# A change to a kernel

A Trainium2 kernel in raw Bass. Each change is traced through the code before it is run; then its result is given, and at the end why.

## The inputs

From the reference program:

~~~python
kernel_name = 'mk_seq_preln_d1_jaxref_r4_292138'
_drawn_inputs = setup_inputs
def setup_inputs(seed: int=0):
    np.random.seed(seed)
    _w = jnp.asarray
    def _L0_attn_setup():
        import jax, jax.numpy as jnp
        import numpy as np
        DIM = 256
        N_HEADS = 16
        HEAD_DIM = DIM // N_HEADS
        D_LATENT = 64
        B, T = (1, 1024)
        key = jax.random.key(seed)
        ks = jax.random.split(key, 6)
        s = 0.02
        return {'x': jax.random.normal(ks[0], (B, T, DIM), dtype=jnp.float32), 'W_DKV': jax.random.normal(ks[1], (DIM, D_LATENT), dtype=jnp.float32) * s, 'W_UK': jax.random.normal(ks[2], (D_LATENT, DIM), dtype=jnp.float32) * s, 'W_UV': jax.random.normal(ks[3], (D_LATENT, DIM), dtype=jnp.float32) * s, 'W_UQ': jax.random.normal(ks[4], (DIM, DIM), dtype=jnp.float32) * s, 'W_O': jax.random.normal(ks[5], (DIM, DIM), dtype=jnp.float32) * s}
    _L0_attn_in = _L0_attn_setup()
    def _L0_ffn_setup():
        import jax, jax.numpy as jnp
        import numpy as np
        D_MODEL = 256
        D_FF = 512
        NUM_EXPERTS = 8
        TOP_K = 2
        BATCH, SEQ = (2, 512)
        key = jax.random.key(seed)
        ks = jax.random.split(key, 5)
        s = 0.02
        x = jax.random.normal(ks[0], (BATCH, SEQ, D_MODEL), jnp.float32)
        Wr = jax.random.normal(ks[1], (D_MODEL, NUM_EXPERTS), jnp.float32) * s
        temp = jnp.ones((1,), jnp.float32)
        W1 = jax.random.normal(ks[2], (NUM_EXPERTS, D_MODEL, 2 * D_FF), jnp.float32) * s
        b1 = jnp.zeros((NUM_EXPERTS, 2 * D_FF), jnp.float32)
        W2 = jax.random.normal(ks[3], (NUM_EXPERTS, D_FF, D_MODEL), jnp.float32) * s
        b2 = jnp.zeros((NUM_EXPERTS, D_MODEL), jnp.float32)
        return {'x': x, 'Wr': Wr, 'temp': temp, 'W1': W1, 'b1': b1, 'W2': W2, 'b2': b2}
    _L0_ffn_in = _L0_ffn_setup()
    _d = {'L0_attn_x': _L0_attn_in['x'], 'L0_attn_W_DKV': _L0_attn_in['W_DKV'], 'L0_attn_W_UK': _L0_attn_in['W_UK'], 'L0_attn_W_UV': _L0_attn_in['W_UV'], 'L0_attn_W_UQ': _L0_attn_in['W_UQ'], 'L0_attn_W_O': _L0_attn_in['W_O'], 'L0_ffn_Wr': _L0_ffn_in['Wr'], 'L0_ffn_temp': _L0_ffn_in['temp'], 'L0_ffn_W1': _L0_ffn_in['W1'], 'L0_ffn_b1': _L0_ffn_in['b1'], 'L0_ffn_W2': _L0_ffn_in['W2'], 'L0_ffn_b2': _L0_ffn_in['b2']}
    _x0 = _d['L0_attn_x']
    _d['L0_attn_x'] = jax.random.normal(jax.random.fold_in(jax.random.key(seed), 1), (4, 1024, 256), dtype=_x0.dtype)
    del _x0
    return _d
def setup_inputs(seed=0):
    import zlib
    import numpy as np
    out = dict(_drawn_inputs(seed))
    spreads = {'L0_ffn_b1': (0.0, 0.8), 'L0_ffn_b2': (0.0, 0.8)}
    factors = {'L0_attn_W_DKV': 8.0,
     'L0_attn_W_UK': 8.0,
     'L0_attn_W_UV': 8.0,
     'L0_attn_W_UQ': 8.0,
     'L0_attn_W_O': 8.0,
     'L0_ffn_W1': 3.029,
     'L0_ffn_W2': 3.007}
    for name, (base, spread) in spreads.items():
        noise = np.random.default_rng([zlib.crc32(name.encode()), seed]).standard_normal(out[name].shape)
        drawn = base * np.exp(spread * noise) if base else spread * noise
        out[name] = jnp.asarray(drawn.astype(out[name].dtype))
    for name, factor in factors.items():
        out[name] = (out[name] * factor).astype(out[name].dtype)
    return out
~~~

## The kernel

This version passes the check below. Parts that the changes do not touch are left out, as marked.

~~~python
from contextlib import ExitStack
import concourse.bass as bass
from concourse import mybir
F32 = mybir.dt.float32
BF16 = mybir.dt.bfloat16
I32 = mybir.dt.int32
U32 = mybir.dt.uint32
ALU = mybir.AluOpType
ACT = mybir.ActivationFunctionType
AX = mybir.AxisListType
P = 128
BATCH, SEQ, D = 4, 1024, 256
NTOK = BATCH * SEQ
DC = D // P
LAT = 64
HEADS, HD = 16, 16
QUAD = 4
NQUAD = BATCH * HEADS // QUAD
CHUNK = 512
# ... lines 20 to 32 left out
def project_phase(nc, dram, x, w_dkv, w_uk, w_uv, w_uq):
    with ExitStack() as ctx:
        def sb(name, shape, dt=F32):
            return ctx.enter_context(nc.sbuf_tensor(name, shape, dt))
        def ps(name, shape, dt=F32):
            return ctx.enter_context(nc.psum_tensor(name, shape, dt))
        def sem(name):
            return ctx.enter_context(nc.semaphore(name))
        def pair(make, name, *rest):
            return [make(f"{name}{p}", *rest) for p in range(2)]
        ident = sb("a_ident", [P, P])
# ... lines 44 to 100 left out
        def _(pool):
            nc.gpsimd.memset(ident[:], 0.0).then_inc(ident0, 1)
# ... lines 103 to 111 left out
        def _(act):
            with act.Fori(0, NCHUNK // 2) as it:
                for p in range(2):
# ... lines 115 to 117 left out
                    nc.scalar.activation(xnT[:].rearrange("p c n -> p (c n)"), tv_ps[:],
                                         ACT.Copy).then_inc(xnT_ok, 1)
                    act.wait_ge(qk_ps_ok, it * 2 + p + 1)
                    act.wait_ge(part_out[p], (it + 1) * 32)
                    nc.scalar.activation(part[p][:, :, 0, :], qk_ps[:], ACT.Copy).then_inc(part1_ok, 1)
                    act.wait_ge(rest_ok, it * 2 + p + 2)
                    nc.scalar.activation(part[p][:, :, 1, :], rest[p][:], ACT.Copy).then_inc(part2_ok, 1)
                    act.wait_ge(part3_ok, it * 2 + p + 1)
                    for s, to in ((0, dram["q_parts"]), (1, dram["k_parts"])):
                        act.dma_start(to[:, :, :, bass.ds((it * 2 + p) * CHUNK, CHUNK)].rearrange(
                            "c g q n -> q c g n"), part[p][:, DC * s:DC * s + DC, :, :]).then_inc(part_out[p], 16)
# ... lines 129 to 135 left out
        def _(dve):
            for p in range(2):
                dve.sem_inc(x_free[p], 1)
                dve.sem_inc(part_out[p], 32)
                dve.sem_inc(v_st[p], 16)
            dve.sem_inc(rest_ok, 1)
            dve.sem_inc(v_ok, 1)
            with dve.Fori(0, NCHUNK // 2) as it:
                for p in range(2):
                    dve.wait_ge(x_ok[p], (it + 1) * 16)
                    dve.sem_inc(stats_turn, 1)
                    n = it * (2 * LN_STEPS) + p * LN_STEPS
                    for t in range(TPC):
                        last = nc.vector.bn_stats(stats[:, t, :], x_in[p][:, t, :])
                    last.then_inc(ln_chain, 1)
                    dve.wait_ge(ln_chain, n + 1)
                    dve.sem_inc(stats_turn, 1)
                    for t in range(TPC):
                        last = nc.vector.bn_aggr(mean_var[:, t, :], stats[:, t, :])
                    last.then_inc(ln_chain, 1)
                    dve.wait_ge(ln_chain, n + 2)
                    nc.vector.tensor_scalar(var_eps[:], mean_var[:, :, 1], EPS, None, ALU.add).then_inc(ln_chain, 1)
# ... lines 158 to 160 left out
                    nc.vector.tensor_tensor(newton[:], root[:], root[:], ALU.mult).then_inc(ln_chain, 1)
                    dve.wait_ge(ln_chain, n + 4)
                    nc.vector.tensor_tensor(newton[:], newton[:], var_eps[:], ALU.mult).then_inc(ln_chain, 1)
                    dve.wait_ge(ln_chain, n + 5)
                    nc.vector.tensor_scalar(newton[:], newton[:], -0.5, 1.5, ALU.mult, ALU.add).then_inc(ln_chain, 1)
                    dve.wait_ge(ln_chain, n + 6)
                    nc.vector.tensor_tensor(rstd[:], root[:], newton[:], ALU.mult).then_inc(ln_chain, 1)
                    dve.wait_ge(ln_chain, n + 7)
                    for t in range(TPC):
                        last = nc.vector.tensor_scalar(xn[p][:, t, :], x_in[p][:, t, :], mean_var[:, t, 0:1],
                                                       rstd[:, t:t + 1], ALU.subtract, ALU.mult)
                    last.then_inc(xn_ok[p], 1)
                    dve.wait_ge(xn_ok[p], it + 1)
                    dve.sem_inc(x_free[p], 1)
# ... lines 175 to 183 left out
        def _(pe):
            pe.wait_ge(ident_ok, 1)
            pe.wait_ge(w_in, 64)
            with pe.Fori(0, NCHUNK // 2) as it:
                for p in range(2):
                    pe.wait_ge(xn_ok[p], it + 1)
                    pe.wait_ge(v_ok, it * 2 + p + 1)
                    for c in range(DC):
                        for t in range(TPC):
                            last = nc.tensor.transpose(tv_ps[:, c * CHUNK + t * P:c * CHUNK + (t + 1) * P],
                                                       xn[p][:, t, c * P:(c + 1) * P], ident[:])
                    last.then_inc(xT_ps_ok, 1)
                    pe.wait_ge(xnT_ok, it * 2 + p + 1)
                    for c in range(DC):
                        last = nc.tensor.matmul(ckv_ps[0:LAT, :], wdkv[:, c, :], xnT[:, c, :], start=(c == 0),
                                                stop=(c == DC - 1))
                    last.then_inc(ckv_ps_ok, 1)
                    pe.wait_ge(rest_ok, it * 2 + p + 1)
                    for m in range(DC):
                        for c in range(DC):
                            nc.tensor.matmul(qk_ps[:, m, :], wuq[:, c, m * P:(m + 1) * P], xnT[:, c, :],
                                             start=(c == 0), stop=(c == DC - 1))
                    pe.wait_ge(ckvT_ok, it * 2 + p + 1)
                    for m in range(DC):
                        last = nc.tensor.matmul(qk_ps[:, DC + m, :], wuk[:, m * P:(m + 1) * P], ckvT[:],
                                                start=True, stop=True)
                    last.then_inc(qk_ps_ok, 1)
                    for t in range(TPC):
                        last = nc.tensor.matmul(tv_ps[:, t * D:(t + 1) * D], ckvT[:, t * P:(t + 1) * P], wuv[:],
                                                start=True, stop=True)
                    last.then_inc(v_ps_ok, 1)
HALF = 512
PER_HALF = HALF // P
UNITS = QT + PER_HALF
def prob_unit(u):
# ... lines 219 to 221 left out
    first = max(0, (j - PER_HALF) * P)
    return j, 1, first, HALF - first, j >= PER_HALF
# ... lines 224 to 231 left out
def attention_phase(nc, dram):
# ... lines 233 to 238 left out
    with ExitStack() as ctx:
        def sb(name, shape, dt=F32):
            return ctx.enter_context(nc.sbuf_tensor(name, shape, dt))
        def ps(name, shape, dt=F32):
            return ctx.enter_context(nc.psum_tensor(name, shape, dt))
        def sem(name):
            return ctx.enter_context(nc.semaphore(name))
        def several(make, n, name, *rest):
            return [make(f"{name}{p}", *rest) for p in range(n)]
        ident = sb("b_ident", [P, P], BF16)
# ... lines 249 to 275 left out
        rows_ok = sem("b_rows_ok")
# ... lines 277 to 285 left out
        def _(sp):
            def load(g):
                b, w = divmod(g, RING)
                if g >= RING:
                    sp.wait_ge(prob_sc_ok, PER_QUAD * (g - RING + 1))
                for stack, parts, order in ((q_st[w], dram["q_parts"], Q_PART), (k_st[w], dram["k_parts"], K_PART)):
                    c, first = divmod(w * QUAD * HD, P)
                    for row, g3 in enumerate(order):
                        sp.dma_start(stack[row * HD:(row + 1) * HD, :, :],
                                     parts[c, g3, first:first + QUAD * HD, b * SEQ:(b + 1) * SEQ].rearrange(
                                         "(h r) n -> r h n", h=QUAD)).then_inc(
                            stack_ok[w], 16)
                if g >= 2:
                    sp.wait_ge(v_aug_ok, g - 1)
                sp.dma_start(v_in[g % 2][:], dram["v"].rearrange("(b t p) d -> b p t d", b=BATCH, p=P)[
                    b, :, :, w * QUAD * HD:(w + 1) * QUAD * HD]).then_inc(v_in_ok[g % 2], 16)
            def store(g):
                sp.wait_ge(acc_out[1], g + 1)
                sp.dma_start(dram["ctx"][g], ctx_out[g % 2][:]).then_inc(ctx_st[g % 2], 16)
            load(0)
            for s in range(-2, NQUAD + 1):
                if s + 3 < NQUAD:
                    load(s + 3)
                if s >= 1:
                    store(s - 1)
                if 0 <= s + 1 < NQUAD:
                    g = s + 1
                    sp.wait_ge(rows_ok, g + 1)
# ... lines 314 to 319 left out
        def _(pool):
            for n, t in enumerate((ident, mask_max, mask_prob)):
                nc.gpsimd.memset(t[:], 0.0).then_inc(const0, 1)
            pool.wait_ge(const0, 3)
            nc.gpsimd.affine_select(out=ident[:], in_=ident[:], compare_op=ALU.not_equal, fill=1.0, base=0,
# ... lines 325 to 366 left out
        def _(act):
            def acc_copy(g, half):
# ... lines 369 to 371 left out
                nc.scalar.activation(ctx_out[g % 2][:, half * HALF:(half + 1) * HALF], acc_ps[half][:],
                                     ACT.Copy).then_inc(acc_out[half], 1)
            def rows_copy(g):
# ... lines 375 to 377 left out
                nc.scalar.activation(max_rows[g % 2][:], rows_ps[:], ACT.Copy).then_inc(rows_ok, 1)
# ... lines 379 to 400 left out
        def _(pe):
            def max_scores(g, u, h):
# ... lines 403 to 412 left out
                if diagonal:
                    mm = nc.tensor.matmul(out[:, width - P:width], ident[:], mask_max[:], start=False, stop=True)
                mm.then_inc(max_sc_ok, 1)
            def prob_scores(g, u, h):
                j, half, first, width, diagonal = prob_unit(u)
# ... lines 418 to 423 left out
                q0 = half * HALF + first
                mm = nc.tensor.matmul(out[:, 0:width], k_st[g % RING][0:MAXROWS, h, j * P:(j + 1) * P],
                                      q_st[g % RING][0:MAXROWS, h, q0:q0 + width], start=True, stop=not diagonal)
                if diagonal:
                    mm = nc.tensor.matmul(out[:, 0:P], ident[:], mask_prob[:], start=False, stop=True)
                mm.then_inc(prob_sc_ok, 1)
            def products(unit):
                g, u = divmod(unit, UNITS)
                j, half, first, width, _ = prob_unit(u)
# ... lines 433 to 437 left out
                for h in range(QUAD):
                    mm = nc.tensor.matmul(acc_ps[half][32 * h:32 * h + 2 * HD, first:first + width],
# ... lines 440 to 443 left out
            def max_rows_transposed(g):
                pe.wait_ge(max_part_ok, g + 1)
                if g >= 1:
                    pe.wait_ge(rows_ok, g)
                nc.tensor.transpose(rows_ps[:], max_part[:].rearrange("p a n -> p (a n)"), ident[:]).then_inc(
# ... lines 449 to 452 left out
                for u in range(UNITS):
                    if u == 3 and 0 <= s + 1 < NQUAD:
                        max_rows_transposed(s + 1)
                    for h in range(QUAD):
                        if s + 2 < NQUAD:
                            max_scores(s + 2, u, h)
                        if s >= 0:
                            prob_scores(s, u, h)
                    unit = s * UNITS + u - LAG
                    if unit >= 0:
                        products(unit)
            for unit in range(NQUAD * UNITS - LAG, NQUAD * UNITS):
                products(unit)
EXPERTS, TOP, FF = 8, 2, 512
FC = FF // P
BT = SEQ // P
# ... lines 469 to 476 stand in the diff
    with ExitStack() as ctx:
        def sb(name, shape, dt=F32):
            return ctx.enter_context(nc.sbuf_tensor(name, shape, dt))
        w_sb = (sb("m_w1", [P, EXPERTS, DC, 2 * FF]), sb("m_w2", [P, EXPERTS, FC, D]))
        tile_expert = sb("m_tile_expert", [1, SLOT_TILES + 1], I32)
        tile_row = sb("m_tile_row", [1, SLOT_TILES + 1], I32)
        w_in = ctx.enter_context(nc.semaphore("m_w_in"))
        route_phase(nc, dram, x, w_o, w_r, temp, w1, w2, w_sb, w_in, tile_expert, tile_row, out)
        expert_phase(nc, dram, w_sb, w_in, b1, b2, tile_expert, tile_row, out)
def route_phase(nc, dram, x, w_o, w_r, temp, w1, w2, w_sb, w_in, tile_expert, tile_row, out):
    BIG = 3.0e38
    QUADS = HEADS // QUAD
    with ExitStack() as ctx:
        def sb(name, shape, dt=F32):
            return ctx.enter_context(nc.sbuf_tensor(name, shape, dt))
        def ps(name, shape, dt=F32):
            return ctx.enter_context(nc.psum_tensor(name, shape, dt))
        def sem(name):
            return ctx.enter_context(nc.semaphore(name))
        def pair(make, name, *rest):
            return [make(f"{name}{p}", *rest) for p in range(2)]
        ident = sb("c_ident", [P, P])
        wo = sb("c_wo", [P, DC, D])
        wr = sb("c_wr", [P, DC, EXPERTS])
# ... lines 501 to 503 left out
        x_in = sb("c_x_in", [P, BT, D])
        inv_den = pair(sb, "c_inv_den", [P, HEADS])
        heads = pair(sb, "c_heads", [P, D])
        headsT = pair(sb, "c_headsT", [P, D])
        x2 = sb("c_x2", [P, BT, D])
# ... lines 509 to 515 left out
        slot_row = [pair(sb, f"c_slot_row{p}_", [P, BT, ROW]) for p in range(2)]
        xnT = pair(sb, "c_xnT", [P, DC, P])
        tokens = [P, BT, EXPERTS]
# ... lines 519 to 530 left out
        slot = pair(sb, "r_slot", [P, TOP, BT], I32)
        token_f = sb("r_token_f", [P, BT])
        chosen = sb("r_chosen", [P, EXPERTS, BT], BF16)
        before = sb("r_before", [P, P], BF16)
        ones = sb("r_ones", [P, P], BF16)
        ones_row = sb("r_ones_row", [P, EXPERTS * BT])
        running = sb("r_running", [P, EXPERTS, BT])
        place = sb("r_place", [P, EXPERTS, BT])
        count = sb("r_count", [P, EXPERTS])
        start = sb("r_start", [P, EXPERTS])
        base = sb("r_base", [P, EXPERTS])
        region = sb("r_region", [P, EXPERTS])
        pad_row = sb("r_pad_row", [P, SPARE, ROW])
        pad_slot_f = sb("r_pad_slot_f", [P, EXPERTS])
        pad_slot = sb("r_pad_slot", [P, EXPERTS], I32)
        partition = sb("r_partition", [P, 1])
        count_i = sb("r_count_i", [P, EXPERTS], I32)
        tiles_i = sb("r_tiles_i", [P, EXPERTS], I32)
        tiles = sb("r_tiles", [P, EXPERTS])
        tiles_end = sb("r_tiles_end", [P, EXPERTS])
        jump = sb("r_jump", [P, EXPERTS])
        tile_index = sb("r_tile_index", [P, SLOT_TILES + 1, EXPERTS])
        passed = sb("r_passed", [P, SLOT_TILES + 1, EXPERTS])
        tile_f = sb("r_tile_f", [P, SLOT_TILES + 1])
        rows_ps = pair(ps, "c_rows_ps", [P, QUADS, P])
        headsT_ps = pair(ps, "c_headsT_ps", [P, D])
        proj_ps = ps("c_proj_ps", [P, D])
        xnT_ps = pair(ps, "c_xnT_ps", [P, D])
        router_ps = ps("c_router_ps", [P, 3, EXPERTS * BT])
# ... lines 560 to 567 left out
        rows_ok = sem("c_rows_ok")
# ... lines 569 to 575 left out
        step = sem("c_step")
# ... lines 577 to 595 left out
        def _(sp):
# ... lines 597 to 599 left out
            for b in range(BATCH):
                if b:
                    sp.wait_ge(rows_ok, b * BT)
                sp.dma_start(ctx_in[:], dram["ctx"][b * QUADS:(b + 1) * QUADS, :, :].rearrange(
# ... lines 604 to 617 left out
            sp.dma_start(out[NTOK:OUT_ROWS, :], pad_row[:, 0, 0:D]).then_inc(spare_st, 16)
            sp.dma_start(dram["rows"][EXPERTS * REGION:EXPERTS * REGION + SPARE * P, :].rearrange(
# ... lines 620 to 623 left out
        def _(pool):
            nc.gpsimd.memset(ident[:], 0.0).then_inc(zeroed, 1)
# ... lines 626 to 628 left out
            nc.gpsimd.affine_select(out=ident[:], in_=ident[:], compare_op=ALU.not_equal, fill=1.0, base=0,
# ... lines 630 to 632 left out
            for tile, pattern, base0, by in ((order, [[0, BT], [-1, EXPERTS]], EXPERTS, 0),
                                             (token_f, [[P, BT]], 0, 1),
                                             (tile_index, [[1, SLOT_TILES + 1], [0, EXPERTS]], 0, 0),
                                             (region, [[REGION, EXPERTS]], 0, 0),
# ... lines 637 to 639 left out
            nc.gpsimd.iota(pad_row[:, :, ROW_ID:ROW].bitcast(I32), [[0, SPARE], [0, 1]], base=NTOK,
                           channel_multiplier=1).then_inc(pad_row_ok, 1)
            for b in range(BATCH):
                pool.wait_ge(slot_ok, b + 1)
                pool.wait_ge(copy_ok, b + 1)
                for t in range(BT):
                    for k in range(TOP):
                        nc.gpsimd.indirect_dma_start(
                            out=dram["rows"], out_offset=bass.IndirectOffsetOnAxis(ap=slot[b % 2][:, k, t:t + 1], axis=0),
                            in_=slot_row[b % 2][k][:, t, :], in_offset=None).then_inc(scattered[b % 2], 16)
            pool.wait_ge(pad_row_ok, 1)
            pool.wait_ge(pad_slot_ok, 1)
            for e in range(EXPERTS):
                nc.gpsimd.indirect_dma_start(
                    out=dram["rows"], out_offset=bass.IndirectOffsetOnAxis(ap=pad_slot[:, e:e + 1], axis=0),
                    in_=pad_row[:, 0, :], in_offset=None).then_inc(padded, 16)
            for p in range(2):
                pool.wait_ge(scattered[p], 16 * TOP * BT * BATCH // 2)
            pool.wait_ge(padded, 16 * EXPERTS)
        @block.vector
        def _(dve):
            done = [0]
            def then(ins):
                done[0] += 1
                ins.then_inc(step, 1)
                dve.wait_ge(step, done[0])
            def wide(ap, n=EXPERTS):
                return ap.unsqueeze(2).to_broadcast([P, ap.shape[1], n])
            def normalise(b, t):
                n = b * BT + t
                view = rows_ps[t % 2][:].rearrange("p g (h s r) -> p (g h) s r", h=QUAD, s=2)
                dve.wait_ge(rows_ok, n + 1)
                nc.vector.reciprocal(inv_den[t % 2][:], view[:, :, 1, 0]).then_inc(inv_den_ok, 1)
                dve.wait_ge(inv_den_ok, n + 1)
                nc.vector.tensor_tensor(heads[t % 2][:].rearrange("p (h r) -> p h r", r=HD), view[:, :, 0, :],
                                        inv_den[t % 2][:].unsqueeze(2).to_broadcast([P, HEADS, HD]),
                                        ALU.mult).then_inc(heads_ok, 1)
            def residual(b, t):
# ... lines 678 to 682 left out
                nc.vector.tensor_tensor(x2[:, t, :], proj_ps[:], x_in[:, t, :], ALU.add).then_inc(x2_ok, 1)
            def layer_norm(b):
                dve.wait_ge(x2_ok, (b + 1) * BT)
                for t in range(BT):
                    last = nc.vector.bn_stats(stats[:, t, :], x2[:, t, :])
                then(last)
                for t in range(BT):
                    last = nc.vector.bn_aggr(mean_var[:, t, :], stats[:, t, :])
                then(last)
                then(nc.vector.tensor_scalar(var_eps[:], mean_var[:, :, 1], EPS, None, ALU.add))
                nc.vector.reciprocal(inv_var[:], var_eps[:]).then_inc(inv_var_ok, 1)
                dve.wait_ge(root_ok, b + 1)
                then(nc.vector.tensor_tensor(newton[:], root[:], root[:], ALU.mult))
                then(nc.vector.tensor_tensor(newton[:], newton[:], var_eps[:], ALU.mult))
                then(nc.vector.tensor_scalar(newton[:], newton[:], -0.5, 1.5, ALU.mult, ALU.add))
                then(nc.vector.tensor_tensor(rstd[:], root[:], newton[:], ALU.mult))
                if b >= 2:
                    dve.wait_ge(scattered[b % 2], 16 * TOP * BT * (b // 2))
                for t in range(BT):
                    last = nc.vector.tensor_scalar(slot_row[b % 2][0][:, t, 0:D], x2[:, t, :], mean_var[:, t, 0:1],
                                                   rstd[:, t:t + 1], ALU.subtract, ALU.mult)
                last.then_inc(xn_ok, 1)
            def route(b):
                rows = slot_row[b % 2]
                dve.wait_ge(logit_ps_ok, b + 1)
                then(nc.vector.tensor_scalar(logits[:], logit_ps, inv_temp[:, 0:1], None, ALU.mult))
                values = logits
                for k in range(TOP):
                    then(nc.vector.tensor_reduce(top[k][:], values[:], AX.X, ALU.max))
                    then(nc.vector.tensor_tensor(rank[:], values[:], wide(top[k][:]), ALU.is_equal))
                    then(nc.vector.tensor_tensor(rank[:], rank[:], order[:], ALU.mult))
                    then(nc.vector.tensor_reduce(key[:], rank[:], AX.X, ALU.max))
                    then(nc.vector.tensor_tensor(one_hot[k][:], order[:], wide(key[:]), ALU.is_equal))
                    if k == 0:
                        then(nc.vector.tensor_scalar(second[:], one_hot[0][:], -2 * (BIG / 2), BIG / 2, ALU.mult,
                                                     ALU.add))
                        then(nc.vector.tensor_tensor(second[:], second[:], logits[:], ALU.min))
                        values = second
                nc.vector.tensor_tensor(chosen[:].rearrange("p e t -> p t e"), one_hot[0][:], one_hot[1][:],
                                        ALU.add).then_inc(chosen_ok, 1)
                nc.vector.tensor_tensor(gap[:], top[1][:], top[0][:], ALU.subtract).then_inc(gap_ok, 1)
                then(nc.vector.tensor_tensor(base[:], region[:], start[:], ALU.add))
                dve.wait_ge(power_ok, b + 1)
                then(nc.vector.tensor_scalar(total[:], power[:], 1.0, None, ALU.add))
                then(nc.vector.reciprocal(total[:], total[:]))
                nc.vector.tensor_copy(rows[0][:, :, ROW_W], total[:])
                nc.vector.tensor_tensor(rows[1][:, :, ROW_W], power[:], total[:], ALU.mult)
                for k in range(TOP):
                    nc.vector.tensor_copy(rows[k][:, :, ROW_ID].bitcast(I32), token_f[:])
                then(nc.vector.tensor_scalar(token_f[:], token_f[:], float(SEQ), None, ALU.add))
                dve.wait_ge(counts_ok, b + 1)
                then(nc.vector.tensor_tensor_scan(running[:].rearrange("p e t -> p (e t)"), ones_row[:],
                                                  router_ps[:, 2, :], 0.0, ALU.mult, ALU.add))
# ... lines 736 to 738 left out
                then(nc.vector.tensor_tensor(place[:], place[:], wide(base[:], BT), ALU.add))
                then(nc.vector.tensor_tensor(place[:], place[:], prefix_ps, ALU.add))
                then(nc.vector.tensor_tensor(start[:], start[:], count[:], ALU.add))
                for k in range(TOP):
                    then(nc.vector.tensor_tensor(picked[:], one_hot[k][:], place[:].rearrange("p e t -> p t e"),
                                                 ALU.mult))
                    then(nc.vector.tensor_reduce(slot_f[:], picked[:], AX.X, ALU.add))
                    then(nc.vector.tensor_copy(slot[b % 2][:, k, :], slot_f[:]))
                dve.sem_inc(slot_ok, 1)
            def tables():
                then(nc.vector.tensor_tensor(pad_slot_f[:], region[:], start[:], ALU.add))
                then(nc.vector.tensor_scalar(pad_slot_f[:], pad_slot_f[:], partition[:, 0:1], None, ALU.add))
                then(nc.vector.tensor_copy(pad_slot[:], pad_slot_f[:]))
                dve.sem_inc(pad_slot_ok, 1)
                then(nc.vector.tensor_scalar(count_i[:], start[:], float(P - 1), None, ALU.add))
# ... lines 754 to 756 left out
                then(nc.vector.tensor_tensor_scan(tiles_end[:], ones_row[:, 0:EXPERTS], tiles[:], 0.0, ALU.mult,
                                                  ALU.add))
                then(nc.vector.tensor_scalar(jump[:], tiles[:], -float(P), float(REGION), ALU.mult, ALU.add))
                then(nc.vector.tensor_tensor(passed[:], tile_index[:],
                                             tiles_end[:].unsqueeze(1).to_broadcast([P, SLOT_TILES + 1, EXPERTS]),
                                             ALU.is_ge))
                then(nc.vector.tensor_reduce(tile_f[:], passed[:], AX.X, ALU.add))
                then(nc.vector.tensor_scalar(tile_expert[:], tile_f[0:1, :], float(EXPERTS - 1), None, ALU.min))
                then(nc.vector.tensor_tensor(passed[:], passed[:],
                                             jump[:].unsqueeze(1).to_broadcast([P, SLOT_TILES + 1, EXPERTS]),
                                             ALU.mult))
                then(nc.vector.tensor_reduce(tile_f[:], passed[:], AX.X, ALU.add))
                then(nc.vector.scalar_tensor_tensor(out=tile_row[:], in0=tile_index[0:1, :, 0], scalar=float(P),
                                                    in1=tile_f[0:1, :], op0=ALU.mult, op1=ALU.add))
            nc.vector.memset(ones[:], 1.0)
# ... lines 772 to 788 left out
        def _(act):
            for b in range(BATCH + 1):
                for t in range(BT):
                    if b:
                        act.wait_ge(xnT_ps_ok, (b - 1) * BT + t + 1)
                        nc.scalar.activation(xnT[t % 2][:].rearrange("p c n -> p (c n)"), xnT_ps[t % 2][:],
                                             ACT.Copy).then_inc(xnT_ok, 1)
                    if b < BATCH:
                        act.wait_ge(headsT_ps_ok, b * BT + t + 1)
                        nc.scalar.activation(headsT[t % 2][:], headsT_ps[t % 2][:], ACT.Copy).then_inc(headsT_ok, 1)
                if b < BATCH:
# ... lines 800 to 802 left out
                    nc.scalar.activation(slot_row[b % 2][1][:, :, 0:D], slot_row[b % 2][0][:, :, 0:D],
                                         ACT.Copy).then_inc(copy_ok, 1)
# ... lines 805 to 808 left out
        def _(pe):
            def rows(b, t):
# ... lines 811 to 813 left out
                for g in range(QUADS):
                    last = nc.tensor.transpose(rows_ps[t % 2][:, g, :], ctx_in[:, g, t * P:(t + 1) * P], ident[:])
                last.then_inc(rows_ok, 1)
            def turned(b, t):
# ... lines 818 to 821 left out
                for c in range(DC):
                    last = nc.tensor.transpose(headsT_ps[t % 2][:, c * P:(c + 1) * P],
                                               heads[t % 2][:, c * P:(c + 1) * P], ident[:])
                last.then_inc(headsT_ps_ok, 1)
            def project(b, t):
# ... lines 827 to 830 left out
                for c in range(DC):
                    last = nc.tensor.matmul(proj_ps[:], headsT[t % 2][:, c * P:(c + 1) * P], wo[:, c, :],
                                            start=(c == 0), stop=(c == DC - 1))
                last.then_inc(proj_ok, 1)
            def normal_turned(b, t):
# ... lines 836 to 840 left out
                for c in range(DC):
                    last = nc.tensor.transpose(xnT_ps[t % 2][:, c * P:(c + 1) * P],
                                               slot_row[b % 2][0][:, t, c * P:(c + 1) * P], ident[:])
                last.then_inc(xnT_ps_ok, 1)
            def router(b, t):
# ... lines 846 to 848 left out
                for c in range(DC):
                    last = nc.tensor.matmul(logit_ps[:, t, :], xnT[t % 2][:, c, :], wr[:, c, :],
                                            start=(c == 0), stop=(c == DC - 1))
                if t == BT - 1:
                    last.then_inc(logit_ps_ok, 1)
            def counts(b):
# ... lines 855 to 857 left out
                nc.tensor.matmul(router_ps[:, 2, :], ones[:], flat, start=True,
# ... lines 859 to 861 left out
            for b in range(BATCH + 1):
                if b < BATCH:
                    pe.wait_ge(ctx_in_ok, 16 * (b + 1))
                for t in range(BT + 2):
                    if b < BATCH and t < BT:
                        rows(b, t)
                    if b and t < BT:
                        normal_turned(b - 1, t)
                    if b < BATCH and 1 <= t <= BT:
                        turned(b, t - 1)
                    if b and 1 <= t <= BT:
                        router(b - 1, t - 1)
                    if b < BATCH and t >= 2:
                        project(b, t - 2)
                if b:
                    counts(b - 1)
def expert_phase(nc, dram, w_sb, w_in, b1, b2, tile_expert, tile_row, out):
    with ExitStack() as ctx:
        def sb(name, shape, dt=F32):
            return ctx.enter_context(nc.sbuf_tensor(name, shape, dt))
        def ps(name, shape, dt=F32):
# ... lines 883 to 890 stand in the diff
        bias_in = [sb("e_b1_in", [P, H1 // P]), sb("e_b2_in", [P, H2 // P])]
        bias_rest = [sb("e_b1_rest", [P, H1 // P]), sb("e_b2_rest", [P, H2 // P])]
# ... lines 893 to 905 stand in the diff
        hiddenT_ps = ps("e_hiddenT_ps", [P, FF])
        y_ps = [ps(f"e_y_ps{n}", [P, D]) for n in range(2)]
        ident0 = sem("e_ident0")
        ident_ok = sem("e_ident_ok")
        bias_in_ok = sem("e_bias_in_ok")
# ... lines 911 to 917 stand in the diff
        a_ok = sem("e_a_ok")
        gate_ok = sem("e_gate_ok")
        hidden_ok = sem("e_hidden_ok")
        hiddenT_ps_ok = sem("e_hiddenT_ps_ok")
        hiddenT_ok = sem("e_hiddenT_ok")
        y_ps_ok = sem("e_y_ps_ok")
        token_ok = sem("e_token_ok")
        y_ok = sem("e_y_ok")
        turn = sem("e_turn")
# ... lines 927 to 970 stand in the diff
                whole, rest, part = bias_in[n], bias_rest[n], bias_part[n]
                nc.vector.tensor_copy(part[:, 0, :], whole[:]).then_inc(chain, 1)
                dve.wait_ge(chain, 5 * n + 1)
                nc.vector.tensor_tensor(rest[:], whole[:], part[:, 0, :], ALU.subtract).then_inc(chain, 1)
                dve.wait_ge(chain, 5 * n + 2)
                nc.vector.tensor_copy(part[:, 1, :], rest[:]).then_inc(chain, 1)
                dve.wait_ge(chain, 5 * n + 3)
# ... lines 978 to 1073 stand in the diff
        "k_parts": nc.dram_tensor("k_parts", [DC, PARTS, P, NTOK], BF16).ap(),
        "v": nc.dram_tensor("v_rows", [NTOK, D], F32).ap(),
        "ctx": nc.dram_tensor("ctx_cols", [NQUAD, P, SEQ], F32).ap(),
        "rows": nc.dram_tensor("slot_rows", [EXPERTS * REGION + SPARE * P, ROW], F32).ap(),
    }
    x = x.rearrange("b t d -> (b t) d")
    project_phase(nc, dram, x, w_dkv, w_uk, w_uv, w_uq)
    attention_phase(nc, dram)
    mixed_phase(nc, dram, x, w_o, w_r, temp, w1, b1, w2, b2, out)
_INS = ["L0_attn_x", "L0_attn_W_DKV", "L0_attn_W_UK", "L0_attn_W_UV", "L0_attn_W_UQ", "L0_attn_W_O", "L0_ffn_Wr",
        "L0_ffn_temp", "L0_ffn_W1", "L0_ffn_b1", "L0_ffn_W2", "L0_ffn_b2"]
def kernel(**inputs):
    import numpy as _np
    import concourse.bacc as _bacc
    from concourse.bass_utils import run_bass_kernel_spmd as _run
    nc = _bacc.Bacc("TRN2", target_bir_lowering=False, num_devices=1)
    arrays, args = {}, []
# ... lines 1091 to 1094 left out
    args.append(nc.dram_tensor("out_dram", (OUT_ROWS, D), F32, kind="ExternalOutput").ap())
    build(nc, *args)
    r = _run(nc, [arrays], core_ids=[0])
    return r.results[0]["out_dram"][:NTOK].reshape(BATCH, SEQ, D)
~~~

## The check

Each version is built for the chip and then run in the instruction-level simulator with its race detector on. The run must end, and the outputs must be finite and agree with the reference within bounds. A version can fail by a data race, a semaphore race, a deadlock, NaN or inf, wrong values, a read of memory that it has not written, or a refusal by the build. The simulator fills memory that was never written with NaN and refuses most reads of bytes that still belong to an earlier tile.

## Change 1, to the kernel above

~~~diff
--- before.py
+++ after.py
@@ -469,8 +469,10 @@
 REGION = NTOK + P
 ROW_W, ROW_ID, ROW = D, D + 1, D + 2
 SLOT_TILES = (TOP * NTOK + EXPERTS * (P - 1)) // P
-SLOT_UNROLL = 4
-SLOT_TILES += -SLOT_TILES % SLOT_UNROLL
+ROW_BUFS = 5
+SLOT_UNROLL = 2 * ROW_BUFS
+SLOT_LEAD = 2
+SLOT_TILES += -(SLOT_TILES - SLOT_LEAD) % SLOT_UNROLL
 SPARE = SLOT_TILES + 1 - TOP * NTOK // P
 OUT_ROWS = NTOK + P
 def mixed_phase(nc, dram, x, w_o, w_r, temp, w1, b1, w2, b2, out):
@@ -883,8 +885,8 @@
             return ctx.enter_context(nc.psum_tensor(name, shape, dt))
         def sem(name):
             return ctx.enter_context(nc.semaphore(name))
-        U = SLOT_UNROLL
-        LOOPS = SLOT_TILES // U
+        U, B = SLOT_UNROLL, ROW_BUFS
+        LOOPS = (SLOT_TILES - SLOT_LEAD) // U
         H1, H2 = 2 * FF * EXPERTS, D * EXPERTS
         w1_sb, w2_sb = w_sb
         ident = sb("e_ident", [P, P])
@@ -893,13 +895,13 @@
         bias_part = [sb("e_b1_part", [P, PARTS, H1 // P], BF16), sb("e_b2_part", [P, PARTS, H2 // P], BF16)]
         bias = [sb("e_b1", [PARTS, EXPERTS, 2 * FF], BF16), sb("e_b2", [PARTS, EXPERTS, D], BF16)]
         ones = sb("e_ones", [PARTS, P], BF16)
-        rows = [sb(f"e_rows{n}", [P, ROW]) for n in range(U)]
+        rows = [sb(f"e_rows{n}", [P, ROW]) for n in range(B)]
         rowsT = [sb(f"e_rowsT{n}", [P, D]) for n in range(2)]
         gate = [sb(f"e_gate{n}", [P, FF]) for n in range(2)]
         hidden = [sb(f"e_hidden{n}", [P, FF]) for n in range(2)]
         hiddenT = [sb(f"e_hiddenT{n}", [P, FF]) for n in range(2)]
-        token = [sb(f"e_token{n}", [P, 1], I32) for n in range(U)]
-        y = [sb(f"e_y{n}", [P, D]) for n in range(U)]
+        token = [sb(f"e_token{n}", [P, 1], I32) for n in range(B)]
+        y = [sb(f"e_y{n}", [P, D]) for n in range(B)]
         rowsT_ps = ps("e_rowsT_ps", [P, D])
         a_ps = [ps(f"e_a_ps{n}", [P, FF]) for n in range(2)]
         g_ps = [ps(f"e_g_ps{n}", [P, FF]) for n in range(2)]
@@ -911,7 +913,7 @@
         chain = sem("e_chain")
         bias_ok = sem("e_bias_ok")
         ones_ok = sem("e_ones_ok")
-        rows_ok = [sem(f"e_rows_ok{n}") for n in range(U)]
+        rows_ok = [sem(f"e_rows_ok{n}") for n in range(B)]
         rowsT_ps_ok = sem("e_rowsT_ps_ok")
         rowsT_ok = sem("e_rowsT_ok")
         g_ok = sem("e_g_ok")
@@ -927,44 +929,60 @@
         added = sem("e_added")
         landed = sem("e_landed")
         block = ctx.enter_context(nc.Block())
+        def steps(eng, step):
+            for n in range(SLOT_LEAD):
+                step(n, n, n)
+            with eng.Fori(0, LOOPS) as it:
+                for t in range(SLOT_LEAD, SLOT_LEAD + U):
+                    step(it * U + t, t, None)
+            for n in range(SLOT_TILES, SLOT_TILES + 2):
+                step(n, n, n)
+        def cycle(n, c, back=0):
+            if isinstance(n, int):
+                return (n - back) // B
+            return (n - c) // B + (c - back) // B
         @block.sync
         def _(sp):
-            def load(n, t, by_value):
-                row = sp.value_load(tile_row[0:1, n:n + 1] if by_value else tile_row[0:1, bass.ds(n, 1)],
+            def load(n, c):
+                row = sp.value_load(tile_row[0:1, n:n + 1] if isinstance(n, int) else tile_row[0:1, bass.ds(n, 1)],
                                     min_val=0, max_val=EXPERTS * REGION + (SPARE - 1) * P)
-                sp.dma_start(rows[t][:], dram["rows"][bass.ds(row, P), :]).then_inc(rows_ok[t], 16)
+                sp.dma_start(rows[c % B][:], dram["rows"][bass.ds(row, P), :]).then_inc(rows_ok[c % B], 16)
             sp.dma_start(bias_in[0][:], b1.rearrange("e (q n) -> (e q) n", n=H1 // P)).then_inc(bias_in_ok, 16)
             sp.dma_start(bias_in[1][:], b2.rearrange("e (q n) -> (e q) n", n=H2 // P)).then_inc(bias_in_ok, 16)
-            load(0, 0, True)
+            load(0, 0)
+            load(1, 1)
             sp.wait_ge(chain, 2 * 5)
             for n in range(2):
                 for q in range(PARTS):
                     sp.dma_start(bias[n][q:q + 1, :, :].rearrange("o e n -> o (e n)").rearrange(
                         "o (p n) -> o p n", p=P), bias_part[n][:, q, :]).then_inc(bias_ok, 16)
             with sp.Fori(0, LOOPS) as it:
-                for t in range(1, U + 1):
-                    sp.wait_ge(y_ok, it * U + t + 1)
-                    load(it * U + t, t % U, False)
+                for c in range(SLOT_LEAD, SLOT_LEAD + U):
+                    sp.wait_ge(y_ok, it * U + c + 1)
+                    load(it * U + c, c)
         @block.gpsimd
         def _(pool):
-            pool.sem_inc(landed, U)
+            pool.sem_inc(landed, B)
             nc.gpsimd.memset(ident[:], 0.0).then_inc(ident0, 1)
             pool.wait_ge(ident0, 1)
             nc.gpsimd.affine_select(out=ident[:], in_=ident[:], compare_op=ALU.not_equal, fill=1.0, base=0,
                                     pattern=[[-1, P]], channel_multiplier=1).then_inc(ident_ok, 1)
+            def add(n, c):
+                pool.wait_ge(y_ok, n + 1 + B)
+                pool.sem_inc(turn, 1)
+                nc.gpsimd.indirect_dma_start(
+                    out=out, out_offset=bass.IndirectOffsetOnAxis(ap=token[c % B][:], axis=0), in_=y[c % B][:],
+                    in_offset=None, compute_op=ALU.add).then_inc(added, 16)
+                pool.wait_ge(added, (n + 1) * 16)
+                pool.sem_inc(landed, 1)
+            for n in range(SLOT_LEAD):
+                add(n, n)
             with pool.Fori(0, LOOPS) as it:
-                for t in range(U):
-                    pool.wait_ge(y_ok, it * U + t + 1 + U)
-                    pool.sem_inc(turn, 1)
-                    nc.gpsimd.indirect_dma_start(
-                        out=out, out_offset=bass.IndirectOffsetOnAxis(ap=token[t][:], axis=0), in_=y[t][:],
-                        in_offset=None, compute_op=ALU.add).then_inc(added, 16)
-                    pool.wait_ge(added, (it * U + t + 1) * 16)
-                    pool.sem_inc(landed, 1)
-            pool.wait_ge(added, SLOT_TILES * 16)
+                for c in range(SLOT_LEAD, SLOT_LEAD + U):
+                    add(it * U + c, c)
         @block.vector
         def _(dve):
-            dve.sem_inc(y_ok, U)
+            dve.sem_inc(y_ok, B)
             nc.vector.memset(ones[:], 1.0).then_inc(ones_ok, 1)
             dve.wait_ge(bias_in_ok, 32)
             for n in range(2):
@@ -978,96 +996,97 @@
                 nc.vector.tensor_tensor(rest[:], rest[:], part[:, 1, :], ALU.subtract).then_inc(chain, 1)
                 dve.wait_ge(chain, 5 * n + 4)
                 nc.vector.tensor_copy(part[:, 2, :], rest[:]).then_inc(chain, 1)
-            def rows_turned(n, p):
+            def rows_turned(n, c):
                 dve.wait_ge(rowsT_ps_ok, n + 1)
-                nc.vector.tensor_copy(rowsT[p][:], rowsT_ps[:]).then_inc(rowsT_ok, 1)
+                nc.vector.tensor_copy(rowsT[c % 2][:], rowsT_ps[:]).then_inc(rowsT_ok, 1)
+            def gated(n, c):
+                dve.wait_ge(a_ok, n + 1)
+                dve.wait_ge(gate_ok, n + 1)
+                nc.vector.tensor_tensor(hidden[c % 2][:], a_ps[c % 2][:], gate[c % 2][:],
+                                        ALU.mult).then_inc(hidden_ok, 1)
+            def weighted(n, c):
+                dve.wait_ge(landed, n + 1)
+                dve.wait_ge(y_ps_ok, n + 1)
+                nc.vector.tensor_copy(token[c % B][:], rows[c % B][:, ROW_ID:ROW].bitcast(I32)).then_inc(token_ok, 1)
+                nc.vector.tensor_scalar(y[c % B][:], y_ps[c % 2][:], rows[c % B][:, ROW_W:ROW_W + 1], None,
+                                        ALU.mult).then_inc(y_ok, 1)
+            def step(n, c, value):
+                if value is None or n + 1 < SLOT_TILES:
+                    rows_turned(n + 1, c + 1)
+                if value is None or n < SLOT_TILES:
+                    gated(n, c)
+                if value is None or n >= 2:
+                    weighted(n - 2, c - 2)
             rows_turned(0, 0)
-            with dve.Fori(0, LOOPS) as it:
-                def gated(t):
-                    dve.wait_ge(a_ok, it * U + t + 1)
-                    dve.wait_ge(gate_ok, it * U + t + 1)
-                    nc.vector.tensor_tensor(hidden[t % 2][:], a_ps[t % 2][:], gate[t % 2][:],
-                                            ALU.mult).then_inc(hidden_ok, 1)
-                def weighted(t):
-                    dve.wait_ge(landed, it * U + t + 1)
-                    dve.wait_ge(y_ps_ok, it * U + t + 1)
-                    nc.vector.tensor_copy(token[t][:], rows[t][:, ROW_ID:ROW].bitcast(I32)).then_inc(token_ok, 1)
-                    nc.vector.tensor_scalar(y[t][:], y_ps[t % 2][:], rows[t][:, ROW_W:ROW_W + 1], None,
-                                            ALU.mult).then_inc(y_ok, 1)
-                for t in range(U + 2):
-                    if t < U:
-                        rows_turned(it * U + t + 1, (t + 1) % 2)
-                        gated(t)
-                    if t >= 2:
-                        weighted(t - 2)
+            steps(dve, step)
         @block.scalar
         def _(act):
-            with act.Fori(0, LOOPS) as it:
-                def silu(t):
-                    act.wait_ge(g_ok, it * U + t + 1)
-                    nc.scalar.activation(gate[t % 2][:], g_ps[t % 2][:], ACT.Silu).then_inc(gate_ok, 1)
-                def hidden_turned(t):
-                    act.wait_ge(hiddenT_ps_ok, it * U + t + 1)
-                    nc.scalar.activation(hiddenT[t % 2][:], hiddenT_ps[:], ACT.Copy).then_inc(hiddenT_ok, 1)
-                for t in range(U + 1):
-                    if t < U:
-                        silu(t)
-                    if t >= 1:
-                        hidden_turned(t - 1)
+            def silu(n, c):
+                act.wait_ge(g_ok, n + 1)
+                nc.scalar.activation(gate[c % 2][:], g_ps[c % 2][:], ACT.Silu).then_inc(gate_ok, 1)
+            def hidden_turned(n, c):
+                act.wait_ge(hiddenT_ps_ok, n + 1)
+                nc.scalar.activation(hiddenT[c % 2][:], hiddenT_ps[:], ACT.Copy).then_inc(hiddenT_ok, 1)
+            def step(n, c, value):
+                if value is None or n < SLOT_TILES:
+                    silu(n, c)
+                if value is None or 1 <= n <= SLOT_TILES:
+                    hidden_turned(n - 1, c - 1)
+            steps(act, step)
         @block.tensor
         def _(pe):
-            def rows_turned(n, t):
-                for c in range(DC):
-                    last = nc.tensor.transpose(rowsT_ps[:, c * P:(c + 1) * P], rows[t][:, c * P:(c + 1) * P], ident[:])
+            def rows_turned(n, c):
+                pe.wait_ge(rows_ok[c % B], (cycle(n, c) + 1) * 16)
+                if not isinstance(n, int) or n >= 1:
+                    pe.wait_ge(rowsT_ok, n)
+                for d in range(DC):
+                    last = nc.tensor.transpose(rowsT_ps[:, d * P:(d + 1) * P], rows[c % B][:, d * P:(d + 1) * P],
+                                               ident[:])
                 last.then_inc(rowsT_ps_ok, 1)
+            def expert_of(n):
+                return pe.value_load(tile_expert[0:1, n:n + 1] if isinstance(n, int) else tile_expert[0:1, bass.ds(n, 1)],
+                                     min_val=0, max_val=EXPERTS - 1)
+            def up(n, c, expert):
+                pe.wait_ge(rowsT_ok, n + 1)
+                for out_ps, first, done in ((g_ps[c % 2], FF, g_ok), (a_ps[c % 2], 0, a_ok)):
+                    nc.tensor.matmul(out_ps[:], ones[:], bias[0][:, bass.ds(expert, 1), first:first + FF].rearrange(
+                        "p e n -> p (e n)"), start=True, stop=False)
+                    for d in range(DC):
+                        last = nc.tensor.matmul(out_ps[:], rowsT[c % 2][:, d * P:(d + 1) * P],
+                                                w1_sb[:, bass.ds(expert, 1), d, first:first + FF].rearrange(
+                                                    "p e n -> p (e n)"), start=False, stop=(d == DC - 1))
+                    last.then_inc(done, 1)
+            def hidden_turned(n, c):
+                pe.wait_ge(hidden_ok, n + 1)
+                for f in range(FC):
+                    last = nc.tensor.transpose(hiddenT_ps[:, f * P:(f + 1) * P], hidden[c % 2][:, f * P:(f + 1) * P],
+                                               ident[:])
+                last.then_inc(hiddenT_ps_ok, 1)
+            def down(n, c, expert):
+                pe.wait_ge(y_ok, n - 1 + B)
+                nc.tensor.matmul(y_ps[c % 2][:], ones[:], bias[1][:, bass.ds(expert, 1), :].rearrange(
+                    "p e n -> p (e n)"), start=True, stop=False)
+                pe.wait_ge(hiddenT_ok, n + 1)
+                for f in range(FC):
+                    last = nc.tensor.matmul(y_ps[c % 2][:], hiddenT[c % 2][:, f * P:(f + 1) * P],
+                                            w2_sb[:, bass.ds(expert, 1), f, :].rearrange("p e n -> p (e n)"),
+                                            start=False, stop=(f == FC - 1))
+                last.then_inc(y_ps_ok, 1)
+            def step(n, c, value):
+                if value is None or n + 1 < SLOT_TILES:
+                    rows_turned(n + 1, c + 1)
+                if value is None or n < SLOT_TILES:
+                    up(n, c, expert_of(n))
+                if value is None or n >= 2:
+                    down(n - 2, c - 2, expert_of(n - 2))
+                if value is None or 1 <= n <= SLOT_TILES:
+                    hidden_turned(n - 1, c - 1)
             pe.wait_ge(ident_ok, 1)
-            pe.wait_ge(rows_ok[0], 16)
             rows_turned(0, 0)
             pe.wait_ge(ones_ok, 1)
             pe.wait_ge(w_in, 32 * EXPERTS)
             pe.wait_ge(bias_ok, 16 * 2 * PARTS)
-            with pe.Fori(0, LOOPS) as it:
-                expert = [pe.value_load(tile_expert[0:1, bass.ds(it * U + t, 1)], min_val=0, max_val=EXPERTS - 1)
-                          for t in range(U)]
-                def up(t):
-                    pe.wait_ge(rowsT_ok, it * U + t + 1)
-                    for out_ps, first, done in ((g_ps[t % 2], FF, g_ok), (a_ps[t % 2], 0, a_ok)):
-                        nc.tensor.matmul(out_ps[:], ones[:], bias[0][:, bass.ds(expert[t], 1), first:first + FF].rearrange(
-                            "p e n -> p (e n)"), start=True, stop=False)
-                        for c in range(DC):
-                            last = nc.tensor.matmul(out_ps[:], rowsT[t % 2][:, c * P:(c + 1) * P],
-                                                    w1_sb[:, bass.ds(expert[t], 1), c, first:first + FF].rearrange(
-                                                        "p e n -> p (e n)"), start=False, stop=(c == DC - 1))
-                        last.then_inc(done, 1)
-                def hidden_turned(t):
-                    pe.wait_ge(hidden_ok, it * U + t + 1)
-                    for c in range(FC):
-                        last = nc.tensor.transpose(hiddenT_ps[:, c * P:(c + 1) * P], hidden[t % 2][:, c * P:(c + 1) * P],
-                                                   ident[:])
-                    last.then_inc(hiddenT_ps_ok, 1)
-                def down(t):
-                    pe.wait_ge(y_ok, it * U + t - 1 + U)
-                    nc.tensor.matmul(y_ps[t % 2][:], ones[:], bias[1][:, bass.ds(expert[t], 1), :].rearrange(
-                        "p e n -> p (e n)"), start=True, stop=False)
-                    pe.wait_ge(hiddenT_ok, it * U + t + 1)
-                    for c in range(FC):
-                        last = nc.tensor.matmul(y_ps[t % 2][:], hiddenT[t % 2][:, c * P:(c + 1) * P],
-                                                w2_sb[:, bass.ds(expert[t], 1), c, :].rearrange("p e n -> p (e n)"),
-                                                start=False, stop=(c == FC - 1))
-                    last.then_inc(y_ps_ok, 1)
-                for t in range(U + 2):
-                    if t < U:
-                        if t < U - 1:
-                            pe.wait_ge(rows_ok[t + 1], (it + 1) * 16)
-                        else:
-                            pe.wait_ge(rows_ok[0], (it + 2) * 16)
-                        pe.wait_ge(rowsT_ok, it * U + t + 1)
-                        rows_turned(it * U + t + 1, (t + 1) % U)
-                        up(t)
-                    if t >= 2:
-                        down(t - 2)
-                    if 1 <= t <= U:
-                        hidden_turned(t - 1)
+            steps(pe, step)
 def build(nc, x, w_dkv, w_uk, w_uv, w_uq, w_o, w_r, temp, w1, b1, w2, b2, out):
     dram = {
         "q_parts": nc.dram_tensor("q_parts", [DC, PARTS, P, NTOK], BF16).ap(),
~~~

### Trace

1. Hunks in order.
 - Constants: `ROW_BUFS = 5`, `SLOT_UNROLL = 10`, `SLOT_LEAD = 2`, and a new rounding of `SLOT_TILES`.
 - Expert phase header: `LOOPS = (SLOT_TILES - SLOT_LEAD) // U`. `rows`, `token`, `y` and `rows_ok` go from 4 to 5.
 - New helpers `steps` (2 static steps, a loop, 2 static steps) and `cycle`.
 - SP: `load(0)` and `load(1)` ahead of the loop, then `c` in 2..11, waiting on `y_ok`.
 - Pool: `add(0)`, `add(1)`, then the loop. `landed` is seeded with 5 and the final `added` wait is gone.
 - DVE: `y_ok` is seeded with 5. `rows_turned`, `gated` and `weighted` are pipelined across trips.
 - ACT: `silu` and `hidden_turned` are pipelined the same way.
 - PE: a wait on `rows_ok[c % B]` through `cycle`, value loads per use, and `up`, `down`, `hidden_turned` run through `steps`.

2. Constants. (2*4096 + 8*127)//128 = 9208//128 = 71. The remainder term is -(71-2) % 10 = 1, so `SLOT_TILES` = 72. The old form gave 71 + 1 = 72 as well. `SPARE` = 72 + 1 - 64 = 9, unchanged. `LOOPS` = 70//10 = 7. Table width is 73, so indices 0..72 exist.

3. Space. One more `rows` (258*4 = 1032 bytes), one `y` (1024) and one `token` (4) add about 2 KiB per partition. The large items are `m_w1` at 64 KiB, `m_w2` at 32 KiB and `bias` at 16 + 4 KiB. Growth is small. PSUM holds one `rowsT_ps`, two `a_ps`, two `g_ps`, one `hiddenT_ps` and two `y_ps`: eight banks, unchanged.

4. Slots. In the loop n = 10*it + c, and 10 is a multiple of both 5 and 2, so c % 5 = n % 5 and c % 2 = n % 2 on every trip. For n = 13 (it 1, c 3), both give slot 3 and parity 1.

5. Can a load overwrite a row still in use? `load(n)` waits `y_ok` >= n + 1. The seed is 5 and `weighted(k)` brings it to 6 + k, so the wait needs `weighted(n - 5)`. Load 5 waits for 6, which is `weighted(0)`. That instruction follows `y_ps_ok` >= 1, hence PE's transpose of row 0. The token copy sits ahead of the `y` write on the same DVE FIFO. The same chain orders increments on `rows_ok[0]`: load 5 is issued only after PE waited for load 0. The slot is free when rewritten.

6. Pool and DVE. `add(n)` waits `y_ok` >= n + 6, exactly `weighted(n)`. `landed` becomes 6 + n after it. `weighted(n)` waits `landed` >= n + 1, hence `add(n - 5)`, the previous user of `y[n % 5]`. The last add, n = 71, waits `added` >= 1152 inside `add`, so the removed final wait is duplicated there. Each accumulating DMA also waits for its predecessor, as the Trainium skill's page "DMA: Bandwidth & Descriptors" requires for accumulates on the same bytes.

7. PE, DVE and ACT in steady state, step n.
 - PE runs `rows_turned(n+1)`, `up(n)`, `down(n-2)`, `hidden_turned(n-1)`.
 - `up(n)` overwrites `g_ps` and `a_ps` of n - 2. It waits `rowsT_ok` >= n + 1, which DVE issues after `gated(n-2)`, itself after `gate_ok` >= n - 1. Both readers have finished.
 - `hidden_turned(n-1)` overwrites `hiddenT_ps`; the preceding `down(n-2)` waited `hiddenT_ok` >= n - 1, so ACT's copy is done.
 - `down(n-2)` waits `y_ok` >= n + 2, which is `weighted(n-4)`, the earlier reader of that `y_ps`.
 - `rowsT[(n+1) % 2]` is rewritten only after transpose n + 1, which stands behind `up(n-1)` on PE.
 - First trips: n = 0 does transpose 1 and `up(0)`. n = 1 does transpose 2, `up(1)`, `hidden_turned(0)`. n = 2 does transpose 3, `up(2)`, `down(0)`, `hidden_turned(1)`. Each wait has its producer in an earlier or concurrent step, so the pipeline starts.

8. Does `cycle` give the right count? `rows_turned(1,1)` is static: 1//5 = 0, wait for 16. `rows_turned(13,13-10=3)` in trip 1: (13-3)//5 + 3//5 = 2, wait for 48. Slot 3 loads are 3, 8, 13, so 48 is load 13. The counts agree. Whether the expression type accepts `//` by 5 is not shown.

9. Last trip, it = 6, t = 11, so n = 71. Question: is the lookahead `rows_turned(n + 1, c + 1)` matched by a load? The guard is `if value is None or n + 1 < SLOT_TILES:`, and in the loop `value` is `None`, so the guard is always true. PE calls `rows_turned(72, 12)`. Its slot is 12 % 5 = 2 and its cycle is 60//5 + 12//5 = 12 + 2 = 14. The wait is `rows_ok[2]` >= 15*16 = 240.

10. Producers of `rows_ok[2]`. SP issues load 0, load 1 and, in the loop, n = 10*it + c for c in 2..11, so at most 60 + 11 = 71. Slot 2 receives 2, 7, 12, ..., 67, which is 14 loads and 14*16 = 224. Load 72 would be the fifteenth and is never issued. The old loop `for t in range(1, U + 1)` did reach it*4 + 4 = 72, matching its lookahead; the new range ends one short.

11. Consequence. PE stops at 240 against 224, before `up(71)`. DVE's `rows_turned(72, 12)` in the same step waits `rowsT_ps_ok` >= 73, and only 72 transposes (0..71) are issued. ACT waits in `silu(71)` for `g_ok` >= 72, and Pool waits for later `y_ok` values. No other printed line increments `rows_ok[2]`. The static tail guard does skip tile 73 and beyond, but it comes after the loop and cannot help.

12. Weighing. The buffer reuse and accumulate chains close. The `//` on a loop expression and the 20 value loads per trip leave a small chance of a build refusal. The missing 73rd load is independent of schedule and data: PE waits for ever in the final step of trip 6. The forecast is a hang.

Verdict before the run: it deadlocks (chance of passing: 4 in 100).

### Result

The version deadlocked.

~~~text
DeadlockException: Deadlock detected!
simulate(): machine quiescent with 8 timeline(s) still parked — deadlock:
  The program has branches, so an instruction said to be still to come may never run.
  Core 0: PE is stuck at I-13731 (EventSemaphore, just before kernel.py:1043): e_rows_ok2 (Sem196) is 224 and must be >= 240. Everything found on this core that adds to it has run; SP I-12065 (DMACopy, kernel.py:949) is the last in program order.
  Core 0: ACT is stuck at I-12545 (Activation, kernel.py:1026): e_g_ok (Sem201) is 71 and must be >= 72. PE I-12737 (Matmult, kernel.py:1055) adds 1 on each pass of its loop, and PE is stuck in that loop at I-13731; 9 more instructions would add to it.
  Core 0: SP is stuck at I-13954 (EventSemaphore): barrier_Pool_Activation_PE_DVE_SP_release (Sem97) is 0 and must be >= 1. PL I-13957 (EventSemaphore) would add 4, but comes 22 instructions after I-12271, where PL is stuck.
  Core 0: PL is stuck at I-12271 (EventSemaphore, just before kernel.py:973): e_y_ok (Sem209) is 74 and must be >= 75. DVE I-12359 (TensorScalarPtr, kernel.py:1011) adds 1 on each pass of its loop, and DVE is stuck in that loop at I-12453; 11 more instructions would add to it.
  Core 0: DVE is stuck at I-12453 (TensorCopy, kernel.py:1001): e_rowsT_ps_ok (Sem199) is 72 and must be >= 73. PE I-12696 (Matmult, kernel.py:1043) adds 1 on each pass of its loop, and PE is stuck in that l
~~~

## Trying a fix

Steps 9 to 11 found it: `e_rows_ok2` stands at 224 where PE needs 240, because `load(72)` is missing. The repair supplies that load, guarded by `y_ok`, since table entry 72 exists and the looped lookahead on PE and DVE then stays intact.

~~~diff
--- before.py
+++ after.py
@@ -961,4 +961,6 @@
                     sp.wait_ge(y_ok, it * U + c + 1)
                     load(it * U + c, c)
+            sp.wait_ge(y_ok, SLOT_TILES + 1)
+            load(SLOT_TILES, SLOT_TILES)
         @block.gpsimd
         def _(pool):
~~~

The fifteenth load of slot 2 brings `rows_ok[2]` to 240. Its wait, `y_ok` >= 73, needs `weighted(67)`, which runs in step 69, ahead of the blocked transpose, and frees slot 2. PE then issues transpose 72 and DVE copies it. The static tail needs `y_ok` 74 and 75, from `weighted(68)` and `weighted(69)`. Space is unchanged. The remaining risk is a race or wrong value that the hang hid in the last tiles. Chance of passing: 90 in 100.

The patched version passed the check.

The run confirms that one load of tile 72, behind `y_ok` >= 73, ends the hang, and no race or wrong value showed in the last tiles; the patched version was not run on a chip. It cures the fault: the missing producer now exists. It gives up no overlap and no part of the change. Tile 72 is only fetched and transposed, never multiplied.

## Why change 1 failed

The deciding rule is semaphore arithmetic in the code: each wait of a lookahead needs its own producer, on the last trip too. The earlier code had the same lookahead but matched it with `range(1, U + 1)`, up to 17*4 + 4 = 72. A chip would hang too, since the Trainium skill's page "Debugging Trainium Hangs" lists unsatisfiable semaphore waits as a cause. The chip case is not run.

The trace in hindsight. The forecast was right, by the real cause. Steps 9 and 10 decided it, and step 11's follow-on waits hold as well. The doubt in steps 8 and 12 about `//` on a loop expression and about the value loads is settled: the build accepted the kernel, and the wait value in the message confirms the cycle count. The buffer chains of steps 5 to 7 agree with the patched version, which kept those waits and only added one load with its own wait.

To carry over. When a software pipeline is carried across loop trips, count the producer's last index against the consumer's unguarded lookahead on the final trip, slot by slot. A guard that works only in the static tail does not shorten the loop's own lookahead.
